# A change to a kernel

A Trainium2 kernel in raw Bass. Each change is traced through the code before it is run; then its result is given, and at the end why.

## The kernel

This version passes the check below. Parts that the changes do not touch are left out, as marked.

~~~python
from contextlib import ExitStack
import numpy as np
import concourse.bass as bass
from concourse import mybir
F32 = mybir.dt.float32
F32R = mybir.dt.float32r
BF16 = mybir.dt.bfloat16
I32 = mybir.dt.int32
U32 = mybir.dt.uint32
ALU = mybir.AluOpType
ACT = mybir.ActivationFunctionType
AX_X = mybir.AxisListType.X
P = 128
EPS = 1e-5
FLOOR = 0.25
ds = bass.ds
def product(pe, out, l_hi, l_lo, r_hi, r_lo, first=True, last=True):
    pe.matmul(out, l_hi, r_hi, start=first, stop=False)
    pe.matmul(out, l_hi, r_lo, start=False, stop=False)
    return pe.matmul(out, l_lo, r_hi, start=False, stop=last)
# ... lines 21 to 23 left out
def attention_phase(nc, d, x, cT_in, wmod, wqkv, wo, mask):
    NB, S, H = x.shape
    D = P
    HC = H // P
    NT = S // P
    NBLK = S // 512
    GQ = 256
# ... lines 31 to 34 left out
    with ExitStack() as ctx:
        sb = lambda n, s, t: ctx.enter_context(nc.sbuf_tensor(n, s, t))
        sem = lambda n: ctx.enter_context(nc.semaphore(n))
        bank = [ctx.enter_context(nc.psum_tensor(f"a_bank{i}", [P, 512], F32)) for i in range(8)]
        s_bank, t_bank, o_bank = bank[0:4], bank[4:6], bank[6:8]
        rows, ident = d.mod_rows, d.ident
        X = sb("X", [P, 2, NT, H], F32)
# ... lines 42 to 53 left out
        mv = sb("mv", [P, NT, 2], F32)
        veps = sb("veps", [P, NT], F32)
        rstd = sb("rstd", [P, NT], F32)
# ... lines 57 to 68 left out
        flat = prob[:, :, :].rearrange("p a s -> p (a s)")
        wmod_sb = flat[:, 0:HC * 6 * H].rearrange("p (k n) -> p k n", k=HC)
        w_raw = flat[:, HC * 6 * H:HC * (6 * H + 3 * D)].rearrange("p (k n) -> p k n", k=HC)
# ... lines 72 to 84 left out
        x_loaded = sem("x_loaded")
# ... lines 86 to 88 left out
        w_split = sem("w_split")
# ... lines 90 to 94 left out
        mv_done = sem("mv_done")
        veps_done = sem("veps_done")
        rstd_done = sem("rstd_done")
# ... lines 98 to 379 left out
            def aggregate(n):
                hold(dve, d, stats_done, NT * n + NT)
                for t in range(NT):
                    dve.bn_aggr(mv[:, t, :], stats[:, t, :]).then_inc(mv_done, 1)
            def normalise(n, buffer):
                dve.wait_ge(rstd_done, n + 1)
                for t in range(NT):
                    dve.tensor_scalar(xhat[:, t, :], X[:, buffer, t, :], mv[:, t, 0:1], rstd[:, t:t + 1],
                                      ALU.subtract, ALU.mult).then_inc(xhat_done, 1)
# ... lines 389 to 502 left out
def inside(n, count):
    return not isinstance(n, int) or 0 <= n < count
def split_weights(eng, raw, hi, lo, done, n):
# ... lines 506 to 512 stand in the diff
    sem = lambda n: ctx.enter_context(nc.semaphore(f"{tag}_{n}"))
# ... lines 514 to 520 stand in the diff
    f.xT_mm, f.xT_hi_done, f.xT_lo_done = sem("xT_mm"), sem("xT_hi_done"), sem("xT_lo_done")
    f.gate_mm, f.up_mm, f.silu_done, f.prod_done = sem("gate_mm"), sem("up_mm"), sem("silu_done"), sem("prod_done")
    f.aT_mm, f.aT_hi_done, f.aT_lo_done = sem("aT_mm"), sem("aT_hi_done"), sem("aT_lo_done")
    f.y_mm, f.y_out, f.rows_ready = sem("y_mm"), sem("y_out"), sem("rows_ready")
    flat = lambda t, par: t[:, par, :, :].rearrange("p c t -> p (c t)")
    def pe_turn_rows(pe, m, par, rows):
# ... lines 527 to 533 stand in the diff
        pe.wait_ge(f.prod_done, m + 1)
        if inside(m - 1, count):
            pe.wait_ge(f.aT_lo_done, m)
# ... lines 537 to 549 stand in the diff
            pe.wait_ge(f.y_out, m - 1)
        hi, lo = weights[2]
        for c in range(IC):
            mm = product(pe, f.y_bank[par][:, 0:H], aT_hi[:, par, c, :], aT_lo[:, par, c, :], hi(c), lo(c),
                         c == 0, c == IC - 1)
# ... lines 555 to 561 stand in the diff
    def act_silu(act, m, par):
        act.wait_ge(f.gate_mm, m + 1)
# ... lines 564 to 570 stand in the diff
        dve.tensor_tensor(flat(aT_lo, par), a_bank[:, 0:I], flat(aT_hi, par).bitcast(F32),
                          ALU.subtract).then_inc(f.aT_lo_done, 1)
    def dve_products(dve, m, par):
        dve.wait_ge(f.silu_done, m + 1)
        dve.wait_ge(f.up_mm, m + 1)
        dve.tensor_tensor(prod[:, par, :], silu_g[:, par, :], u_bank[:, 0:I], ALU.mult).then_inc(f.prod_done, 1)
    f.pe_turn_rows, f.pe_turn_products, f.pe_gate_up, f.pe_down = pe_turn_rows, pe_turn_products, pe_gate_up, pe_down
    f.act_rows_high, f.act_products_high, f.act_silu = act_rows_high, act_products_high, act_silu
# ... lines 579 to 591 stand in the diff
    HC, IC = H // P, I // P
    E = d.E
# ... lines 594 to 605 stand in the diff
        su_hi, su_lo = sb("su_hi", [P, HC, I], F32R), sb("su_lo", [P, HC, I], F32R)
        sd_hi, sd_lo = sb("sd_hi", [P, IC, H], F32R), sb("sd_lo", [P, IC, H], F32R)
# ... lines 608 to 637 stand in the diff
        route, rank_mm, placed = sem("route"), sem("rank_mm"), sem("placed")
        sent = [sem(f"sent{g}") for g in range(len(d.groups) - 1)]
        z_v = x1.rearrange("(b t p) h -> b p t h", p=P, t=TB)
        block = ctx.enter_context(nc.Block())
# ... lines 642 to 647 stand in the diff
            peeled = 4 if g == 0 else 2
            for n in range(first, first + peeled):
# ... lines 650 to 785 stand in the diff
                                  ALU.mult).then_inc(f.y_out, 1)
            def shared_out(m, par):
# ... lines 788 to 877 stand in the diff
    IC = I // P
    NBLK = d.blocks
    W = HC * I
    with ExitStack() as ctx:
        sb = lambda n, s, t: ctx.enter_context(nc.sbuf_tensor(n, s, t))
        sem = lambda n: ctx.enter_context(nc.semaphore(n))
        f = gated_blocks(ctx, nc, d, "e", NBLK, H, I)
        w_raw = sb("e_w_raw", [P, 3 * W], F32)
# ... lines 886 to 890 left out
        count = sb("count", [P, E], F32)
# ... lines 892 to 897 left out
        shift = sb("shift", [P, E + 1], F32)
# ... lines 899 to 908 left out
        w_loaded, w_split = sem("e_w_loaded"), sem("e_w_split")
        zeroed, padded, moving = sem("zeroed"), sem("padded"), sem("moving")
        plan, last_sent = sem("plan"), sem("last_sent")
# ... lines 912 to 917 left out
        half = lambda m, par: m // 2 if isinstance(m, int) else (m - par) // 2
        def steps(eng, step):
# ... lines 920 to 931 left out
        def _(sp):
            for m, src in enumerate((gate_w, up_w, down_w)):
                sp.dma_start(w_raw[:, W * m:W * m + W], src[0].rearrange("p a b -> p (a b)")).then_inc(first_loaded, 16)
            sp.wait_ge(zeroed, 2)
            sp.dma_start(d.x_rows[d.spare_row:d.spare_row + P * E, :].rearrange("(e p) h -> p e h", p=P),
                         zeros[:].unsqueeze(1).to_broadcast([P, E, H])).then_inc(padded, 16)
            sp.wait_ge(free_known, 1)
            for e in range(E):
                row = sp.value_load(free_i[0:1, e:e + 1], min_val=0, max_val=d.all_rows - P)
# ... lines 941 to 947 stand in the diff
            def store(m, par):
                sp.wait_ge(f.y_out, m + 1)
                rows = slice(P * m, P * m + P) if isinstance(m, int) else ds(P * m, P)
                sp.dma_start(d.y_rows[rows, :], y[:, par, :]).then_inc(y_stored[par], 16)
            def step(n, par):
                if inside(n + 2, NBLK):
                    hold(sp, d, f.xT_mm, n + 1)
                    load(n + 2, par)
                if inside(n - 2, NBLK):
                    store(n - 2, par)
# ... lines 958 to 1001 left out
            def step(n, par):
                if inside(n - 2, NBLK):
                    output(n - 2, par)
                if inside(n - 1, NBLK):
                    f.act_products_high(act, n - 1, 1 - par)
                if inside(n + 1, NBLK):
                    f.act_rows_high(act, n + 1, 1 - par)
                f.act_silu(act, n, par)
# ... lines 1010 to 1023 left out
            def step(n, par):
                if par == 0:
                    who[:] = experts(n // 2 if isinstance(n, int) else half(n, 0))
                e = who[2 + par]
                if inside(n - 2, NBLK):
                    f.pe_down(pe, n - 2, par, weights(who[par]))
                if inside(n - 1, NBLK):
                    f.pe_turn_products(pe, n - 1, 1 - par)
                if inside(n + 1, NBLK):
                    turn_rows(n + 1, 1 - par)
                pe.wait_ge(w_split, 2 * e + 2)
                f.pe_gate_up(pe, n, par, weights(e))
# ... lines 1036 to 1047 left out
        def _(dve):
            p = [0]
            def op(ins):
                ins.then_inc(plan, 1)
                p[0] += 1
                dve.wait_ge(plan, p[0])
# ... lines 1054 to 1089 left out
            def step(n, par):
                if inside(n - 1, NBLK):
                    f.dve_products_low(dve, n - 1, 1 - par)
                if inside(n + 1, NBLK):
                    f.dve_rows_low(dve, n + 1, 1 - par)
                f.dve_products(dve, n, par)
# ... lines 1096 to 1098 left out
def last_phase(nc, d, shared_gate, shared_up, shared_down, out):
    H = out.shape[3]
    I = shared_gate.shape[2]
    HC, IC = H // P, I // P
    NT, TB = d.NT, d.NT // d.NB
    EARLY = TB * d.early
    LATE = NT - EARLY
    DEPTH = 4
    with ExitStack() as ctx:
        sb = lambda n, s, t: ctx.enter_context(nc.sbuf_tensor(n, s, t))
        sem = lambda n: ctx.enter_context(nc.semaphore(n))
# ... lines 1110 to 1112 left out
        g_raw, g_hi, g_lo = (matrix("l_g_" + n, HC, I, t) for n, t in (("raw", F32), ("hi", F32R), ("lo", F32R)))
        u_raw, u_hi, u_lo = (matrix("l_u_" + n, HC, I, t) for n, t in (("raw", F32), ("hi", F32R), ("lo", F32R)))
        w_raw, w_hi, w_lo = (matrix("l_d_" + n, IC, H, t) for n, t in (("raw", F32), ("hi", F32R), ("lo", F32R)))
        y1, y2 = sb("y1", [P, 2, DEPTH, H], F32), sb("y2", [P, 2, DEPTH, H], F32)
        first = sb("first", [P, 2, 2, H], F32)
# ... lines 1118 to 1130 stand in the diff
        stored = sem("stored")
        weights = ((g_raw, g_hi, g_lo), (u_raw, u_hi, u_lo), (w_raw, w_hi, w_lo))
        block = ctx.enter_context(nc.Block())
        def tile(g, i):
            return EARLY * g + i
# ... lines 1136 to 1150 left out
        def _(sp):
            for n, src in enumerate((shared_gate, shared_up, shared_down)):
                sp.dma_start(weights[n][0][:], src).then_inc(w_loaded[n], 16)
            for i in range(LATE // 4):
                for g in range(2):
                    n = tile(g, 4 * i)
                    sp.wait_ge(out_done[g], 4 * i + 4)
                    sp.dma_start(out[n // TB, :, n % TB:n % TB + 4, :], d.Z[:, n:n + 4, :]).then_inc(stored, 16)
            sp.wait_ge(stored, 16 * (NT // 4))
        @block.scalar
        def _(act):
            def normalise(i):
                if i >= 2:
# ... lines 1164 to 1170 stand in the diff
                    act.wait_ge(both_done[g], i - 1)
# ... lines 1172 to 1178 stand in the diff
                act.wait_ge(w_loaded[n], 16)
                act.activation(hi[:], raw[:], ACT.Copy).then_inc(w_high, 1)
            f.act_rows_high(act, 0, 0)
            for i in range(LATE):
# ... lines 1183 to 1196 left out
        def _(pe):
            columns = [(lambda c: g_hi[:, c, :], lambda c: g_lo[:, c, :]),
                       (lambda c: u_hi[:, c, :], lambda c: u_lo[:, c, :]),
                       (lambda c: w_hi[:, c, :], lambda c: w_lo[:, c, :])]
            def step(i, par):
                if inside(i - 2, LATE):
                    f.pe_down(pe, i - 2, par, columns)
                if inside(i - 1, LATE):
                    f.pe_turn_products(pe, i - 1, 1 - par)
                if inside(i + 1, LATE):
                    f.pe_turn_rows(pe, i + 1, 1 - par, h[:, 1 - par, :])
                f.pe_gate_up(pe, i, par, columns)
# ... lines 1209 to 1221 left out
        def _(dve):
            def scale(i):
                row = d.mod_rows[:, tile(1, i) // TB, 2 * H:3 * H]
                dve.wait_ge(norm_done, i + 1)
                dve.tensor_tensor(scaled[:, i % 2, :], norm[:, i % 2, :], row, ALU.mult).then_inc(scaled_done, 1)
            def shift(i):
                row = d.mod_rows[:, tile(1, i) // TB, H:2 * H]
                dve.wait_ge(scaled_done, i + 1)
                if i >= 2:
                    dve.wait_ge(f.xT_mm, i - 1)
                dve.tensor_tensor(h[:, i % 2, :], scaled[:, i % 2, :], row, ALU.add).then_inc(f.rows_ready, 1)
# ... lines 1233 to 1238 left out
            def add_shared(i):
                dve.wait_ge(both_done[1], i + 1)
                dve.wait_ge(f.y_mm, i + 1)
                dve.tensor_tensor(with_shared[:, i % 2, :], f.y_bank[i % 2][:, 0:H], both[:, 1, i % 2, :],
                                  ALU.add).then_inc(f.y_out, 1)
            def gate(g, i):
# ... lines 1245 to 1248 left out
                src = with_shared[:, i % 2, :] if g else both[:, 0, i % 2, :]
                dve.tensor_tensor(gated[:, g, i % 2, :], src, gate_row(tile(g, i)), ALU.mult).then_inc(gated_done[g], 1)
            def output(g, i):
# ... lines 1252 to 1259 stand in the diff
            for n, (raw, hi, lo) in enumerate(weights):
                dve.wait_ge(w_high, n + 1)
                dve.tensor_tensor(lo[:], raw[:], hi[:].bitcast(F32), ALU.subtract).then_inc(w_split, 1)
            f.dve_rows_low(dve, 0, 0)
            for i in range(LATE):
# ... lines 1265 to 1304 left out
    d.before = sb("before", [P, P], BF16)
    d.ones = sb("ones", [P, P], BF16)
    d.codes = sb("codes", [P, E], F32)
# ... lines 1308 to 1332 left out
def layer(nc, x, mask, cT_in, wmod, wqkv, wo, shared_gate, shared_up, shared_down, router_w, router_bias,
          gate_w, up_w, down_w, out):
    d = Namespace()
    NB, S, H = x.shape
    E = router_w.shape[2]
    T = NB * S
    TOP = 2
    d.NB, d.NT, d.E = NB, T // P, E
# ... lines 1341 to 1345 left out
    d.x1 = nc.dram_tensor("x1", (T, H), F32, kind="Internal").ap()
    d.x_rows = nc.dram_tensor("x_rows", (d.all_rows, H), F32, kind="Internal").ap()
    d.y_rows = nc.dram_tensor("y_rows", (d.blocks * P, H), F32, kind="Internal").ap()
    with ExitStack() as ctx:
        sb = lambda n, s, t: ctx.enter_context(nc.sbuf_tensor(n, s, t))
        sem = lambda n: ctx.enter_context(nc.semaphore(n))
# ... lines 1352 to 1360 stand in the diff
        d.score = sb("score", [P, TOP, T // P], F32)
        d.s_gate = sem("s_gate")
# ... lines 1363 to 1365 left out
        constants(nc, d, sb, sem, E, d.blocks)
        attention_phase(nc, d, x, cT_in, wmod, wqkv, wo, mask)
# ... lines 1368 to 1374 stand in the diff
def kernel(**inputs):
    from concourse import bacc
# ... lines 1377 to 1379 left out
    H = a["wmod"].shape[0]
    E, _, I = a["ffn_gate_w"].shape
# ... lines 1382 to 1408 left out
~~~

## The check

Each version is built for the chip and then run in the instruction-level simulator with its race detector on. The run must end, and the outputs must be finite and agree with the reference within bounds. A version can fail by a data race, a semaphore race, a deadlock, NaN or inf, wrong values, a read of memory that it has not written, or a refusal by the build. The simulator fills memory that was never written with NaN and refuses most reads of bytes that still belong to an earlier tile. The race detector takes semaphore waits and drains, with what follows from them, as order. Queue order serves between TensorE's matmuls and transposes, except in the row-tile case below; on another engine it does not order a compute instruction's write after an earlier compute instruction's read, whatever the distance. It also counts as data races, when nothing orders them, two engines on one PSUM bank and 32-partition quadrant, reads included; two matmuls from different row tiles of one tiling mode into one bank and quadrant; and two Pool instructions in which different Q7 cores both read or both write the same 16 partitions, the cores being counted from each operand's start partition. A wait on an engine's compute instruction covers its earlier compute instructions. Most reads of SBUF or PSUM bytes last written under another tensor's name are refused, padding included.

## Change 1, to the kernel above

~~~diff
--- before.py
+++ after.py
@@ -506,7 +506,7 @@
     eng.tensor_copy(hi, raw).then_inc(done, 1)
     eng.wait_ge(done, n + 1)
     eng.tensor_tensor(lo, raw, hi.bitcast(F32), ALU.subtract).then_inc(done, 1)
-def gated_blocks(ctx, nc, d, tag, count, H, I):
+def gated_blocks(ctx, nc, d, tag, count, H, I, streams=1):
     HC, IC = H // P, I // P
     f = Namespace()
     sb = lambda n, s, t: ctx.enter_context(nc.sbuf_tensor(f"{tag}_{n}", s, t))
@@ -514,7 +514,7 @@
     f.bank = [ctx.enter_context(nc.psum_tensor(f"{tag}_bank{i}", [P, 512], F32)) for i in range(8)]
     g_bank, u_bank, a_bank, x_bank = f.bank[0:4]
     f.y_bank = f.bank[4:6]
-    xT_hi, xT_lo = sb("xT_hi", [P, 2, HC, P], F32R), sb("xT_lo", [P, 2, HC, P], F32R)
+    xT_hi, xT_lo = sb("xT_hi", [P, 2, streams * HC, P], F32R), sb("xT_lo", [P, 2, streams * HC, P], F32R)
     f.xT_hi, f.xT_lo = xT_hi, xT_lo
     silu_g, prod = sb("silu_g", [P, 2, I], F32), sb("prod", [P, 2, I], F32)
     aT_hi, aT_lo = sb("aT_hi", [P, 2, IC, P], F32R), sb("aT_lo", [P, 2, IC, P], F32R)
@@ -527,7 +527,7 @@
         pe.wait_ge(f.rows_ready, f.ready_at(m))
         if inside(m - 1, count):
             pe.wait_ge(f.xT_lo_done, m)
-        for c in range(HC):
+        for c in range(streams * HC):
             mm = pe.transpose(x_bank[:, P * c:P * c + P], rows[:, P * c:P * c + P], d.ident[:])
         mm.then_inc(f.xT_mm, 1)
     def pe_turn_products(pe, m, par):
@@ -537,13 +537,18 @@
         for c in range(IC):
             mm = pe.transpose(a_bank[:, P * c:P * c + P], prod[:, par, P * c:P * c + P], d.ident[:])
         mm.then_inc(f.aT_mm, 1)
-    def pe_gate_up(pe, m, par, weights):
+    def pe_gate_up(pe, m, par, weights, beside=iter(())):
         pe.wait_ge(f.xT_lo_done, m + 1)
         for out, hi, lo, done in ((g_bank, *weights[0], f.gate_mm), (u_bank, *weights[1], f.up_mm)):
             for c in range(HC):
-                mm = product(pe, out[:, 0:I], xT_hi[:, par, c, :], xT_lo[:, par, c, :], hi(c), lo(c),
-                             c == 0, c == HC - 1)
-            mm.then_inc(done, 1)
+                x_hi, x_lo = xT_hi[:, par, c, :], xT_lo[:, par, c, :]
+                for k, (l, w) in enumerate(((x_hi, hi(c)), (x_hi, lo(c)), (x_lo, hi(c)))):
+                    mm = pe.matmul(out[:, 0:I], l, w, start=(c == 0 and k == 0), stop=(c == HC - 1 and k == 2))
+                    if c == HC - 1 and k == 2:
+                        mm.then_inc(done, 1)
+                    small = next(beside, None)
+                    if small:
+                        small()
     def pe_down(pe, m, par, weights):
         pe.wait_ge(f.aT_lo_done, m + 1)
         if inside(m - 2, count):
@@ -555,7 +560,7 @@
         mm.then_inc(f.y_mm, 1)
     def act_rows_high(act, m, par):
         act.wait_ge(f.xT_mm, m + 1)
-        act.activation(flat(xT_hi, par), x_bank[:, 0:H], ACT.Copy).then_inc(f.xT_hi_done, 1)
+        act.activation(flat(xT_hi, par), x_bank[:, 0:streams * H], ACT.Copy).then_inc(f.xT_hi_done, 1)
     def act_products_high(act, m, par):
         act.wait_ge(f.aT_mm, m + 1)
         act.activation(flat(aT_hi, par), a_bank[:, 0:I], ACT.Copy).then_inc(f.aT_hi_done, 1)
@@ -564,7 +569,7 @@
         act.activation(silu_g[:, par, :], g_bank[:, 0:I], ACT.Silu).then_inc(f.silu_done, 1)
     def dve_rows_low(dve, m, par):
         dve.wait_ge(f.xT_hi_done, m + 1)
-        dve.tensor_tensor(flat(xT_lo, par), x_bank[:, 0:H], flat(xT_hi, par).bitcast(F32),
+        dve.tensor_tensor(flat(xT_lo, par), x_bank[:, 0:streams * H], flat(xT_hi, par).bitcast(F32),
                           ALU.subtract).then_inc(f.xT_lo_done, 1)
     def dve_products_low(dve, m, par):
         dve.wait_ge(f.aT_hi_done, m + 1)
@@ -579,13 +584,15 @@
     f.dve_rows_low, f.dve_products_low, f.dve_products = dve_rows_low, dve_products_low, dve_products
     return f
 def dispatch(pool, d, h_rows, g, sent):
-    TB = h_rows.shape[1]
     first, size = d.groups[g]
-    for n in range(first, first + size):
-        for k in range(2):
-            pool.indirect_dma_start(
-                d.x_rows, bass.IndirectOffsetOnAxis(ap=d.place_i[:, k, n:n + 1], axis=0),
-                h_rows[:, n % TB, :], None).then_inc(sent, 16)
+    CHUNK = h_rows.shape[2]
+    for i in range(first, first + size):
+        for half in range(2):
+            n = d.steps * half + i
+            for k in range(2):
+                pool.indirect_dma_start(
+                    d.x_rows, bass.IndirectOffsetOnAxis(ap=d.place_i[:, k, n:n + 1], axis=0),
+                    h_rows[:, half, i % CHUNK, :], None).then_inc(sent, 16)
 def shared_phase(nc, d, x1, shared_gate, shared_up, shared_down, router_w, router_bias):
     N, H = x1.shape
     I = shared_gate.shape[2]
@@ -594,12 +601,13 @@
     NB = d.NB
     NT = N // P
     TB = NT // NB
-    EARLY = TB * d.early
+    STEPS = d.steps
+    CHUNK = TB // 2
     Z, rows = d.Z, d.mod_rows
     with ExitStack() as ctx:
         sb = lambda n, s, t: ctx.enter_context(nc.sbuf_tensor(n, s, t))
         sem = lambda n: ctx.enter_context(nc.semaphore(n))
-        f = gated_blocks(ctx, nc, d, "s", NT, H, I)
+        f = gated_blocks(ctx, nc, d, "s", STEPS, H, I, streams=2)
         f.ready_at = lambda m: m + 1
         l_bank, r_bank = f.bank[6], f.bank[7]
         sg_hi, sg_lo = sb("sg_hi", [P, HC, I], F32R), sb("sg_lo", [P, HC, I], F32R)
@@ -608,30 +616,32 @@
         rw_raw = sb("rw_raw", [P, HC, E], F32)
         rw_hi, rw_lo = sb("rw_hi", [P, HC, E], F32R), sb("rw_lo", [P, HC, E], F32R)
         bias = sb("bias", [P, E], F32)
-        h_rows = [sb("h_rows", [P, TB, H], F32), d.last_rows]
-        w_raw = d.last_rows[:, :, :].rearrange("p t h -> p (t h)")
+        h_rows = [sb("h_rows", [P, 2, CHUNK, H], F32), d.last_rows]
+        w_raw = d.last_rows[:, :, :, :].rearrange("p s t h -> p (s t h)")
         raw = lambda o, a, b: w_raw[:, o:o + a * b].rearrange("p (a b) -> p a b", a=a)
         sg_raw, su_raw, sd_raw = raw(0, HC, I), raw(HC * I, HC, I), raw(2 * HC * I, IC, H)
-        h = sb("h", [P, 2, H], F32)
-        norm = sb("norm", [P, 2, H], F32)
-        scaled = sb("scaled", [P, 2, H], F32)
+        h = sb("h", [P, 2, 2, H], F32)
+        norm = sb("norm", [P, 2, 2, H], F32)
+        scaled = sb("scaled", [P, 2, 2, H], F32)
         gy = sb("gy", [P, 2, H], F32)
-        mv, rstd = d.mv, d.rstd
+        mv, rstd, offset = d.mv, d.rstd, d.offset
         veps = sb("s_veps", [P, NT], F32)
-        three = lambda n, t=F32: sb(n, [P, TB, E], t)
+        three = lambda n, t=F32: sb(n, [P, CHUNK, 2, E], t)
         logits, probs = three("logits"), three("probs")
         same, coded, pick1, rest, pick2, chosen = (three(n) for n in ("same", "coded", "pick1", "rest", "pick2", "chosen"))
         chosen_bf = three("chosen_bf", BF16)
         slot = three("slot")
-        best1, code1, best2, code2 = (sb(n, [P, TB], F32) for n in ("best1", "code1", "best2", "code2"))
-        total = sb("total", [P, TB], F32)
+        best1, code1, best2, code2 = (sb(n, [P, CHUNK, 2], F32) for n in ("best1", "code1", "best2", "code2"))
+        total = sb("total", [P, CHUNK, 2], F32)
         base = d.base
         w_loaded = [sem(f"s_w_loaded{i}") for i in range(5)]
-        x_loaded = sem("s_x_loaded")
+        x_loaded = [sem(f"s_x_loaded{b}") for b in range(NB)]
+        x_first = sem("s_x_first")
         w_high, w_split = sem("s_w_high"), sem("s_w_split")
         weights = ((rw_raw[:], rw_hi, rw_lo), (sg_raw, sg_hi, sg_lo), (su_raw, su_hi, su_lo), (sd_raw, sd_hi, sd_lo))
         WEIGHT_DMA = (0, 2, 3, 4)
         mv_done, veps_done, rstd_done = sem("s_mv_done"), sem("s_veps_done"), sem("s_rstd_done")
+        offset_done = sem("s_offset_done")
         norm_done, scaled_done, copied = sem("norm_done"), sem("scaled_done"), sem("copied")
         gy_done = sem("gy_done")
         logit_mm, logit_done, prob_done = sem("logit_mm"), sem("logit_done"), sem("prob_done")
@@ -642,6 +652,8 @@
         CHOSEN = 13
         SCORED = CHOSEN + 4
         ROUTE = SCORED + 6
+        FEW = 4
+        ORDER = [b + NB // 2 * half for b in range(NB // 2) for half in range(2)]
         def pairs(eng, g, step, behind_first=None):
             first, size = d.groups[g]
             b = first // TB
@@ -650,136 +662,180 @@
                 step(n, n % 2, b)
                 if n == first and g and behind_first:
                     behind_first(g - 1)
-            with eng.Fori(peeled // 2, size // 2 - 1) as i:
-                step(2 * i + first, 0, b)
-                step(2 * i + (first + 1), 1, b)
+            if size > peeled + 2:
+                with eng.Fori(peeled // 2, size // 2 - 1) as i:
+                    step(2 * i + first, 0, b)
+                    step(2 * i + (first + 1), 1, b)
             step(first + size - 2, 0, b)
             step(first + size - 1, 1, b)
-        def shared(n, b):
-            return 0 <= n < EARLY if isinstance(n, int) else b < d.early
         def tile(n):
             return n if isinstance(n, int) else ds(n, 1)
         def span(n):
             return slice(n, n + 1) if isinstance(n, int) else ds(n, 1)
         def batch(n, b):
             return n // TB if isinstance(n, int) else b
+        def both_halves(b, o):
+            return rows[:, b:b + NB // 2 + 1:NB // 2, o:o + H]
         @block.sync
         def _(sp):
+            for half in range(2):
+                b = NB // 2 * half
+                sp.dma_start(Z[:, TB * b:TB * b + FEW, :], z_v[b, :, 0:FEW, :]).then_inc(x_first, 16)
             for n, (dst, src) in enumerate(((rw_raw[:], router_w), (bias[:], router_bias.to_broadcast([P, E])),
                                             (sg_raw, shared_gate), (su_raw, shared_up), (sd_raw, shared_down))):
                 sp.dma_start(dst, src).then_inc(w_loaded[n], 16)
-            for b in range(NB):
-                sp.dma_start(Z[:, TB * b:TB * b + TB, :], z_v[b]).then_inc(x_loaded, 16)
-                sp.wait_ge(x_loaded, 16 * (b + 1))
+            for b in ORDER:
+                o = FEW if b % (NB // 2) == 0 else 0
+                sp.dma_start(Z[:, TB * b + o:TB * b + TB, :], z_v[b, :, o:TB, :]).then_inc(x_loaded[b], 16)
+            for b in ORDER:
+                sp.wait_ge(x_loaded[b], 16)
         @block.gpsimd
         def _(pool):
-            for b in range(NB):
+            for n, b in enumerate(ORDER):
                 tb = slice(TB * b, TB * b + TB)
-                pool.wait_ge(mv_done, TB * (b + 1))
+                pool.wait_ge(mv_done, TB * (n + 1))
                 pool.tensor_scalar(veps[:, tb], mv[:, tb, 1], EPS, None, ALU.add).then_inc(veps_done, 1)
-                pool.wait_ge(veps_done, b + 1)
+                pool.wait_ge(veps_done, n + 1)
                 pool.tensor_tensor(rstd[:, tb], veps[:, tb], d.minus_half[:], ALU.pow).then_inc(rstd_done, 1)
             for g, (first, size) in enumerate(d.groups[:-1]):
                 pool.wait_ge(placed, 2 * g + 2)
                 pool.wait_ge(copied, first + size)
-                dispatch(pool, d, h_rows[first // TB % 2], g, sent[g])
+                dispatch(pool, d, h_rows[first // CHUNK % 2], g, sent[g])
             for g, (first, size) in enumerate(d.groups[:-1]):
-                pool.wait_ge(sent[g], 32 * size)
+                pool.wait_ge(sent[g], 64 * size)
         @block.scalar
         def _(act):
+            def normalise(m, par, b):
+                if isinstance(m, int) and m == 0:
+                    act.wait_ge(x_first, 32)
+                if isinstance(m, int) and m == FEW:
+                    for k in (b, b + NB // 2):
+                        act.wait_ge(x_loaded[k], 16)
+                if isinstance(m, int) and m % TB == 0:
+                    act.wait_ge(offset_done, 2 * b + 2)
+                    if m:
+                        for k in (b, b + NB // 2):
+                            act.wait_ge(x_loaded[k], 16)
+                for half in range(2):
+                    n = m + STEPS * half
+                    if inside(m - 2, STEPS) and not half:
+                        act.wait_ge(scaled_done, m - 1)
+                    if isinstance(m, int):
+                        src, scale, shift = Z[:, n, :], rstd[:, n:n + 1], offset[:, n:n + 1]
+                    else:
+                        src, scale, shift = Z[:, ds(n, 1), :], rstd[:, ds(n, 1)], offset[:, ds(n, 1)]
+                    act.activation(norm[:, par, half, :], src, ACT.Identity, scale=scale, bias=shift
+                                   ).then_inc(norm_done, 1)
             def copy_rows(m, par, b):
                 act.wait_ge(f.rows_ready, m + 1)
-                if isinstance(m, int) and m == TB:
-                    act.wait_ge(w_split, 4)
-                if isinstance(m, int) and m % TB == 0 and b >= 2:
-                    for g, (first, size) in enumerate(d.groups):
-                        if first // TB == b - 2:
-                            act.wait_ge(sent[g], 32 * size)
-                act.activation(h_rows[b % 2][:, tile(m - TB * b), :], h[:, par, :], ACT.Copy).then_inc(copied, 1)
+                if isinstance(m, int):
+                    chunk, place = m // CHUNK, m % CHUNK
+                    if m == CHUNK:
+                        act.wait_ge(w_split, 4)
+                    if place == 0 and chunk >= 2:
+                        for g, (first, size) in enumerate(d.groups):
+                            if first // CHUNK == chunk - 2:
+                                act.wait_ge(sent[g], 64 * size)
+                else:
+                    chunk = now[0]
+                    place = m - CHUNK * chunk
+                act.activation(h_rows[chunk % 2][:, :, tile(place), :], h[:, par, :, :], ACT.Copy).then_inc(copied, 1)
             def step(n, par, b):
-                if shared(n - 1, b):
+                if inside(n + 2, STEPS):
+                    normalise(n + 2, par, batch(n + 2, b))
+                if inside(n - 1, STEPS):
                     f.act_products_high(act, n - 1, 1 - par)
-                if inside(n + 1, NT):
+                if inside(n + 1, STEPS):
                     f.act_rows_high(act, n + 1, 1 - par)
-                if shared(n, b):
-                    f.act_silu(act, n, par)
-                if inside(n + 2, NT):
+                f.act_silu(act, n, par)
+                if inside(n + 2, STEPS):
                     copy_rows(n + 2, par, batch(n + 2, b))
+            now = [0]
+            normalise(0, 0, 0)
             for n, (raw_w, hi, lo) in enumerate(weights):
                 act.wait_ge(w_loaded[WEIGHT_DMA[n]], 16)
                 act.activation(hi[:], raw_w, ACT.Copy).then_inc(w_high, 1)
+            normalise(1, 1, 0)
             copy_rows(0, 0, 0)
+            f.act_rows_high(act, 0, 0)
             copy_rows(1, 1, 0)
-            f.act_rows_high(act, 0, 0)
             for g, (first, size) in enumerate(d.groups):
+                now[0] = first // CHUNK
                 pairs(act, g, step)
                 act.wait_ge(logit_done, first + size)
-                act.activation(probs[:, first % TB:first % TB + size], logits[:, first % TB:first % TB + size],
-                               ACT.Sigmoid).then_inc(prob_done, 1)
+                own = slice(first % CHUNK, first % CHUNK + size)
+                act.activation(probs[:, own], logits[:, own], ACT.Sigmoid).then_inc(prob_done, 1)
+            f.act_products_high(act, STEPS - 1, 1)
         @block.tensor
         def _(pe):
             columns = [(lambda c: sg_hi[:, c, :], lambda c: sg_lo[:, c, :]),
                        (lambda c: su_hi[:, c, :], lambda c: su_lo[:, c, :]),
                        (lambda c: sd_hi[:, c, :], lambda c: sd_lo[:, c, :])]
             def router(n, par):
-                if inside(n - 1, NT):
+                def small(half, c, k):
+                    x = (f.xT_lo if k == 2 else f.xT_hi)[:, par, HC * half + c, :]
+                    w = (rw_lo if k == 1 else rw_hi)[:, c, :]
+                    mm = pe.matmul(l_bank[:, E * half:E * half + E], x, w, start=(c == 0 and k == 0),
+                                   stop=(c == HC - 1 and k == 2))
+                    if half == 1 and c == HC - 1 and k == 2:
+                        mm.then_inc(logit_mm, 1)
+                return iter([lambda half=half, c=c, k=k: small(half, c, k)
+                             for half in range(2) for c in range(HC) for k in range(3)])
+            def step(n, par, b):
+                if inside(n - 2, STEPS):
+                    f.pe_down(pe, n - 2, par, columns)
+                if inside(n - 1, STEPS):
+                    f.pe_turn_products(pe, n - 1, 1 - par)
+                if inside(n + 1, STEPS):
+                    f.pe_turn_rows(pe, n + 1, 1 - par, flat(h, 1 - par))
+                if inside(n - 1, STEPS):
                     pe.wait_ge(logit_done, n)
-                pe.wait_ge(f.xT_lo_done, n + 1)
-                for c in range(HC):
-                    mm = product(pe, l_bank[:, 0:E], f.xT_hi[:, par, c, :], f.xT_lo[:, par, c, :],
-                                 rw_hi[:, c, :], rw_lo[:, c, :], c == 0, c == HC - 1)
-                mm.then_inc(logit_mm, 1)
-            def step(n, par, b):
-                if shared(n - 2, b):
-                    f.pe_down(pe, n - 2, par, columns)
-                if shared(n - 1, b):
-                    f.pe_turn_products(pe, n - 1, 1 - par)
-                if inside(n + 1, NT):
-                    f.pe_turn_rows(pe, n + 1, 1 - par, h[:, 1 - par, :])
-                if shared(n, b):
-                    f.pe_gate_up(pe, n, par, columns)
-                router(n, par)
+                f.pe_gate_up(pe, n, par, columns, router(n, par))
+            flat = lambda t, par: t[:, par, :, :].rearrange("p s h -> p (s h)")
             def ranks(g):
                 first, size = d.groups[g]
                 pe.wait_ge(route, ROUTE * g + CHOSEN)
-                flat = chosen_bf[:, first % TB:first % TB + size, :].rearrange("p t e -> p (t e)")
-                W = size * E
-                pe.matmul(r_bank[:, 0:W], d.before[:], flat, start=True, stop=False)
-                for s in range(1, size):
-                    pe.matmul(r_bank[:, E * s:W], d.ones[:], flat[:, 0:W - E * s], start=False, stop=s == size - 1)
-                for t in range(size):
-                    mm = pe.matmul(r_bank[:, W:W + E], d.ones[:], flat[:, E * t:E * t + E],
-                                   start=(t == 0), stop=(t == size - 1))
+                picks = chosen_bf[:, first % CHUNK:first % CHUNK + size].rearrange("p t s e -> p (t s e)")
+                W = 2 * size * E
+                pe.matmul(r_bank[:, 0:W], d.before[:], picks, start=True, stop=False)
+                for s in range(1, 2 * size):
+                    pe.matmul(r_bank[:, E * s:W], d.ones[:], picks[:, 0:W - E * s], start=False,
+                              stop=s == 2 * size - 1)
+                for t in range(2 * size):
+                    mm = pe.matmul(r_bank[:, W:W + E], d.ones[:], picks[:, E * t:E * t + E],
+                                   start=(t == 0), stop=(t == 2 * size - 1))
                 mm.then_inc(rank_mm, 1)
-            f.pe_turn_rows(pe, 0, 0, h[:, 0, :])
+            f.pe_turn_rows(pe, 0, 0, flat(h, 0))
             pe.wait_ge(w_split, 4)
             for g in range(len(d.groups)):
                 pairs(pe, g, step, ranks)
             ranks(len(d.groups) - 1)
+            f.pe_down(pe, STEPS - 2, 0, columns)
+            f.pe_turn_products(pe, STEPS - 1, 1)
+            f.pe_down(pe, STEPS - 1, 1, columns)
         @block.vector
         def _(dve):
-            def normalise(m, par, b):
-                if isinstance(m, int) and m % TB == 0:
-                    dve.wait_ge(rstd_done, b + 1)
-                    dve.wait_ge(x_loaded, 16 * (b + 1))
-                dve.tensor_scalar(norm[:, par, :], Z[:, tile(m), :], mv[:, tile(m), 0:1], rstd[:, span(m)],
-                                  ALU.subtract, ALU.mult).then_inc(norm_done, 1)
-                dve.wait_ge(norm_done, m + 1)
-                dve.tensor_tensor(scaled[:, par, :], norm[:, par, :], rows[:, b, 2 * H:3 * H],
+            def scale(m, par, b):
+                dve.wait_ge(norm_done, 2 * m + 2)
+                dve.tensor_tensor(scaled[:, par, :, :], norm[:, par, :, :], both_halves(b, 2 * H),
                                   ALU.mult).then_inc(scaled_done, 1)
             def shift(m, par, b):
                 dve.wait_ge(scaled_done, m + 1)
-                if inside(m - 2, NT):
+                if inside(m - 2, STEPS):
                     dve.wait_ge(f.xT_mm, m - 1)
                     dve.wait_ge(copied, m - 1)
-                dve.tensor_tensor(h[:, par, :], scaled[:, par, :], rows[:, b, H:2 * H],
+                dve.tensor_tensor(h[:, par, :, :], scaled[:, par, :, :], both_halves(b, H),
                                   ALU.add).then_inc(f.rows_ready, 1)
-            def add_logits(n, b):
+            def add_logits(n):
                 if isinstance(n, int) and n == 0:
                     dve.wait_ge(w_loaded[1], 16)
                 dve.wait_ge(logit_mm, n + 1)
-                dve.tensor_tensor(logits[:, tile(n - TB * b), :], l_bank[:, 0:E], bias[:],
-                                  ALU.add).then_inc(logit_done, 1)
+                place = n % CHUNK if isinstance(n, int) else ds(n - CHUNK * now[0], 1)
+                out = logits[:, place].rearrange("p s e -> p (s e)") if isinstance(n, int) else \
+                    logits[:, place].rearrange("p o s e -> p (o s e)")
+                dve.tensor_tensor(out.rearrange("p (s e) -> p s e", s=2),
+                                  l_bank[:, 0:2 * E].rearrange("p (s e) -> p s e", s=2),
+                                  bias[:].unsqueeze(1).to_broadcast([P, 2, E]), ALU.add).then_inc(logit_done, 1)
             def gated(m, par, b):
                 dve.wait_ge(f.y_mm, m + 1)
                 dve.tensor_tensor(gy[:, par, :], f.y_bank[par][:, 0:H], rows[:, b, 3 * H:4 * H],
@@ -788,90 +844,108 @@
                 dve.wait_ge(f.y_out, m + 1)
                 dve.tensor_tensor(Z[:, tile(m), :], gy[:, par, :], Z[:, tile(m), :], ALU.add).then_inc(gy_done, 1)
             def step(n, par, b):
-                if inside(n + 2, NT):
-                    normalise(n + 2, par, batch(n + 2, b))
-                if shared(n - 2, b):
+                if inside(n + 2, STEPS):
+                    scale(n + 2, par, batch(n + 2, b))
+                if inside(n - 2, STEPS):
                     gated(n - 2, par, batch(n - 2, b))
-                if inside(n + 2, NT):
+                if inside(n + 2, STEPS):
                     shift(n + 2, par, batch(n + 2, b))
-                if shared(n - 2, b):
+                if inside(n - 2, STEPS):
                     shared_out(n - 2, par)
-                if shared(n - 1, b):
+                if inside(n - 1, STEPS):
                     f.dve_products_low(dve, n - 1, 1 - par)
-                if inside(n + 1, NT):
+                if inside(n + 1, STEPS):
                     f.dve_rows_low(dve, n + 1, 1 - par)
-                if shared(n, b):
-                    f.dve_products(dve, n, par)
-                add_logits(n, b)
+                f.dve_products(dve, n, par)
+                add_logits(n)
+            def halves(t, first, size):
+                return t.rearrange("p (s t) -> p t s", s=2)[:, first:first + size]
             def choose(g):
                 first, size = d.groups[g]
-                own = slice(first % TB, first % TB + size)
+                own = slice(first % CHUNK, first % CHUNK + size)
                 r = [ROUTE * g]
                 def op(ins):
                     ins.then_inc(route, 1)
                     r[0] += 1
                     dve.wait_ge(route, r[0])
-                wide = lambda v: v[:, own].unsqueeze(2).to_broadcast([P, size, E])
-                codes = d.codes[:].unsqueeze(1).to_broadcast([P, size, E])
+                three_d = lambda v: v[:, own].rearrange("p t s e -> p (t s) e")
+                two_d = lambda v: v[:, own].rearrange("p t s -> p (t s)")
+                wide = lambda v: two_d(v).unsqueeze(2).to_broadcast([P, 2 * size, E])
+                codes = d.codes[:].unsqueeze(1).to_broadcast([P, 2 * size, E])
                 dve.wait_ge(prob_done, g + 1)
-                op(dve.tensor_reduce(best1[:, own], probs[:, own], AX_X, ALU.max))
-                op(dve.tensor_tensor(same[:, own], probs[:, own], wide(best1), ALU.is_equal))
-                op(dve.tensor_tensor(coded[:, own], same[:, own], codes, ALU.mult))
-                op(dve.tensor_reduce(code1[:, own], coded[:, own], AX_X, ALU.max))
-                op(dve.tensor_tensor(pick1[:, own], coded[:, own], wide(code1), ALU.is_equal))
-                op(dve.scalar_tensor_tensor(out=rest[:, own], in0=pick1[:, own], scalar=-4.0, in1=probs[:, own],
+                op(dve.tensor_reduce(two_d(best1), three_d(probs), AX_X, ALU.max))
+                op(dve.tensor_tensor(three_d(same), three_d(probs), wide(best1), ALU.is_equal))
+                op(dve.tensor_tensor(three_d(coded), three_d(same), codes, ALU.mult))
+                op(dve.tensor_reduce(two_d(code1), three_d(coded), AX_X, ALU.max))
+                op(dve.tensor_tensor(three_d(pick1), three_d(coded), wide(code1), ALU.is_equal))
+                op(dve.scalar_tensor_tensor(out=three_d(rest), in0=three_d(pick1), scalar=-4.0, in1=three_d(probs),
                                             op0=ALU.mult, op1=ALU.add))
-                op(dve.tensor_reduce(best2[:, own], rest[:, own], AX_X, ALU.max))
-                op(dve.tensor_tensor(same[:, own], rest[:, own], wide(best2), ALU.is_equal))
-                op(dve.tensor_tensor(coded[:, own], same[:, own], codes, ALU.mult))
-                op(dve.tensor_reduce(code2[:, own], coded[:, own], AX_X, ALU.max))
-                op(dve.tensor_tensor(pick2[:, own], coded[:, own], wide(code2), ALU.is_equal))
-                op(dve.tensor_tensor(chosen[:, own], pick1[:, own], pick2[:, own], ALU.add))
-                op(dve.tensor_copy(chosen_bf[:, own], chosen[:, own]))
+                op(dve.tensor_reduce(two_d(best2), three_d(rest), AX_X, ALU.max))
+                op(dve.tensor_tensor(three_d(same), three_d(rest), wide(best2), ALU.is_equal))
+                op(dve.tensor_tensor(three_d(coded), three_d(same), codes, ALU.mult))
+                op(dve.tensor_reduce(two_d(code2), three_d(coded), AX_X, ALU.max))
+                op(dve.tensor_tensor(three_d(pick2), three_d(coded), wide(code2), ALU.is_equal))
+                op(dve.tensor_tensor(three_d(chosen), three_d(pick1), three_d(pick2), ALU.add))
+                op(dve.tensor_copy(three_d(chosen_bf), three_d(chosen)))
                 assert r[0] == ROUTE * g + CHOSEN
-                tb = slice(first, first + size)
-                op(dve.tensor_tensor(total[:, own], best1[:, own], best2[:, own], ALU.add))
-                op(dve.reciprocal(total[:, own], total[:, own]))
-                op(dve.tensor_tensor(d.score[:, 0, tb], best1[:, own], total[:, own], ALU.mult))
-                op(dve.tensor_tensor(d.score[:, 1, tb], best2[:, own], total[:, own], ALU.mult))
+                op(dve.tensor_tensor(two_d(total), two_d(best1), two_d(best2), ALU.add))
+                op(dve.reciprocal(two_d(total), two_d(total)))
+                for k, best in enumerate((best1, best2)):
+                    op(dve.tensor_tensor(halves(d.score[:, k, :], first, size), best[:, own], total[:, own], ALU.mult))
                 assert r[0] == ROUTE * g + SCORED
             def place(g):
                 first, size = d.groups[g]
-                own = slice(first % TB, first % TB + size)
+                own = slice(first % CHUNK, first % CHUNK + size)
                 r = [ROUTE * g + SCORED]
                 def op(ins):
                     ins.then_inc(route, 1)
                     r[0] += 1
                     dve.wait_ge(route, r[0])
-                tb = slice(first, first + size)
+                three_d = lambda v: v[:, own].rearrange("p t s e -> p (t s) e")
                 dve.wait_ge(rank_mm, g + 1)
-                W = size * E
-                op(dve.tensor_tensor(slot[:, own], r_bank[:, 0:W].rearrange("p (t e) -> p t e", e=E),
-                                     base[:, g, :].unsqueeze(1).to_broadcast([P, size, E]), ALU.add))
+                W = 2 * size * E
+                op(dve.tensor_tensor(three_d(slot), r_bank[:, 0:W].rearrange("p (t e) -> p t e", e=E),
+                                     base[:, g, :].unsqueeze(1).to_broadcast([P, 2 * size, E]), ALU.add))
                 op(dve.tensor_tensor(base[:, g + 1, :], r_bank[:, W:W + E], base[:, g, :], ALU.add))
                 for k, pick in enumerate((pick1, pick2)):
-                    op(dve.tensor_tensor(coded[:, own], slot[:, own], pick[:, own], ALU.mult))
-                    op(dve.tensor_reduce(d.place[:, k, tb], coded[:, own], AX_X, ALU.add))
-                    dve.tensor_copy(d.place_i[:, k, tb], d.place[:, k, tb]).then_inc(placed, 1)
+                    op(dve.tensor_tensor(three_d(coded), three_d(slot), three_d(pick), ALU.mult))
+                    op(dve.tensor_reduce(halves(d.place[:, k, :], first, size), coded[:, own], AX_X, ALU.add))
+                    dve.tensor_copy(halves(d.place_i[:, k, :], first, size),
+                                    halves(d.place[:, k, :], first, size)).then_inc(placed, 1)
                 assert r[0] == ROUTE * (g + 1)
             def aggregate(b):
                 for t in range(TB * b, TB * b + TB):
                     dve.bn_aggr(mv[:, t, :], d.stats1[:, t, :]).then_inc(mv_done, 1)
-            aggregate(0)
+            def offsets(n, b):
+                tb = slice(TB * b, TB * b + TB)
+                dve.wait_ge(rstd_done, n + 1)
+                dve.scalar_tensor_tensor(out=offset[:, tb], in0=mv[:, tb, 0], scalar=-1.0, in1=rstd[:, tb],
+                                         op0=ALU.mult, op1=ALU.mult).then_inc(offset_done, 1)
+            now = [0]
+            for b in ORDER:
+                aggregate(b)
             dve.tensor_copy(base[:, 0, :], d.first_row[:, 0:E]).then_inc(d.base_set, 1)
+            offsets(0, ORDER[0])
+            offsets(1, ORDER[1])
+            scale(0, 0, 0)
+            shift(0, 0, 0)
             for n, (raw_w, hi, lo) in enumerate(weights):
                 dve.wait_ge(w_high, n + 1)
                 dve.tensor_tensor(lo[:], raw_w, hi[:].bitcast(F32), ALU.subtract).then_inc(w_split, 1)
-            for n in range(2):
-                normalise(n, n, 0)
-                shift(n, n, 0)
+            scale(1, 1, 0)
+            shift(1, 1, 0)
             f.dve_rows_low(dve, 0, 0)
-            for b in range(1, NB):
-                aggregate(b)
-            for g in range(len(d.groups)):
+            for n in range(2, NB):
+                offsets(n, ORDER[n])
+            for g, (first, size) in enumerate(d.groups):
+                now[0] = first // CHUNK
                 pairs(dve, g, step, place)
                 choose(g)
             place(len(d.groups) - 1)
+            f.dve_products_low(dve, STEPS - 1, 1)
+            for n in (STEPS - 2, STEPS - 1):
+                gated(n, n % 2, n // TB)
+                shared_out(n, n % 2)
 def experts_phase(nc, d, gate_w, up_w, down_w):
     E, _, HC, I = gate_w.shape
     H = HC * P
@@ -941,7 +1015,7 @@
                 sp.dma_start(d.x_rows[ds(row, P), :], zeros[:]).then_inc(padded, 16)
             sp.wait_ge(padded, 16 * (E + 1))
             sp.wait_ge(plan, PLAN)
-            sp.wait_ge(last_sent, 32 * d.groups[-1][1])
+            sp.wait_ge(last_sent, 64 * d.groups[-1][1])
             def load(m, par):
                 row = first_row(sp, m)
                 sp.dma_start(h[:, par, :], d.x_rows[ds(row, P), :]).then_inc(h_in[par], 16)
@@ -1118,13 +1192,12 @@
         both = sb("both", [P, 2, 2, H], F32)
         with_shared = sb("with_shared", [P, 2, H], F32)
         gated = sb("l_gated", [P, 2, 2, H], F32)
-        offset = sb("offset", [P, LATE], F32)
         norm = sb("l_norm", [P, 2, H], F32)
         scaled = sb("l_scaled", [P, 2, H], F32)
         h = sb("l_h", [P, 2, H], F32)
         w_loaded = [sem(f"l_w_loaded{i}") for i in range(3)]
         w_high, w_split = sem("l_w_high"), sem("l_w_split")
-        offset_done, norm_done, scaled_done = sem("offset_done"), sem("l_norm_done"), sem("l_scaled_done")
+        norm_done, scaled_done = sem("l_norm_done"), sem("l_scaled_done")
         y_in = [[sem(f"y_in{g}_{i}") for i in range(DEPTH)] for g in range(2)]
         two = lambda n: [sem(n + "_early"), sem(n + "_late")]
         first_done, both_done, gated_done, out_done = (two(n) for n in ("first", "both", "gated", "out_done"))
@@ -1164,7 +1237,7 @@
                     act.wait_ge(scaled_done, i - 1)
                 n = tile(1, i)
                 act.activation(norm[:, i % 2, :], d.Z[:, n, :], ACT.Identity, scale=d.rstd[:, n:n + 1],
-                               bias=offset[:, i:i + 1]).then_inc(norm_done, 1)
+                               bias=d.offset[:, n:n + 1]).then_inc(norm_done, 1)
             def first_score(g, i):
                 act.wait_ge(y_in[g][i % DEPTH], 32 * (i // DEPTH) + 32)
                 if i >= 2:
@@ -1172,7 +1245,6 @@
                 n = tile(g, i)
                 act.activation(first[:, g, i % 2, :], y1[:, g, i % DEPTH, :], ACT.Copy,
                                scale=d.score[:, 0, n:n + 1]).then_inc(first_done[g], 1)
-            act.wait_ge(offset_done, 1)
             normalise(0)
             normalise(1)
             for n, (raw, hi, lo) in enumerate(weights):
@@ -1252,8 +1324,6 @@
                 n = tile(g, i)
                 dve.wait_ge(gated_done[g], i + 1)
                 dve.tensor_tensor(d.Z[:, n, :], gated[:, g, i % 2, :], d.Z[:, n, :], ALU.add).then_inc(out_done[g], 1)
-            dve.scalar_tensor_tensor(out=offset[:], in0=d.mv[:, EARLY:, 0], scalar=-1.0, in1=d.rstd[:, EARLY:],
-                                     op0=ALU.mult, op1=ALU.mult).then_inc(offset_done, 1)
             for i in range(2):
                 scale(i)
                 shift(i)
@@ -1352,9 +1422,10 @@
         d.mod_rows = sb("mod_rows", [P, NB, 4 * H], F32)
         d.stats1 = sb("stats1", [P, T // P, 6], F32)
         d.early = NB // 2
-        TB = T // P // NB
-        d.groups = [(TB * b, TB) for b in range(d.early)]
-        d.groups += [(n, TB // 2) for n in range(TB * d.early, T // P, TB // 2)]
+        d.steps = T // P // 2
+        chunk = T // P // NB // 2
+        d.groups = [(n, chunk) for n in range(0, d.steps - chunk, chunk)]
+        d.groups += [(n, chunk // 2) for n in range(d.steps - chunk, d.steps, chunk // 2)]
         d.base = sb("base", [P, len(d.groups) + 1, E], F32)
         d.place_i = sb("place_i", [P, TOP, T // P], I32)
         d.place = sb("place", [P, TOP, T // P], F32)
@@ -1368,7 +1439,8 @@
         d.Z = sb("Z", [P, T // P, H], F32)
         d.mv = sb("s_mv", [P, T // P, 2], F32)
         d.rstd = sb("s_rstd", [P, T // P], F32)
-        d.last_rows = sb("last_rows", [P, T // P // NB, H], F32)
+        d.offset = sb("s_offset", [P, T // P], F32)
+        d.last_rows = sb("last_rows", [P, 2, chunk, H], F32)
         shared_phase(nc, d, d.x1, shared_gate, shared_up, shared_down, router_w, router_bias)
         experts_phase(nc, d, gate_w, up_w, down_w)
         last_phase(nc, d, shared_gate, shared_up, shared_down, out.rearrange("b (t p) h -> b p t h", p=P))
~~~

### Trace

1. The hunks in order:
- `gated_blocks`: `streams` widens xT_hi, xT_lo and x_bank use. `pe_gate_up` inlines `product` and takes an iterator `beside`.
- `dispatch`: two halves per step, `h_rows[:, half, i % CHUNK, :]`, four DMAs per step.
- `shared_phase` declarations: count STEPS; h, norm and scaled gain a half axis; router tensors become [P, CHUNK, 2, E]; semaphores `x_loaded[b]`, `x_first`, `offset_done`.
- `pairs`: the loop is skipped for small groups.
- SP, Pool, ACT, PE, DVE: loads split, normalise moved to ACT, router interleaved, and the tail of the shared expert drained explicitly.
- `experts_phase`: `last_sent` target. `last_phase`: its own offset dropped for `d.offset`. `layer`: new groups, `d.offset`, shape of `last_rows`.

2. Sizes. NB, S and H are not printed. Two streams need 2H <= 512 columns in `x_bank`, so H = 256, HC = 2 fits exactly. The code before the change has a `b >= 2` branch; the example numbers used here are NB = 4, TB = 16: NT = 64, STEPS = 32, CHUNK = 8. Groups are (0,8), (8,8), (16,8), (24,4), (28,4).

3. Does `pairs` visit each step once? Group 0, peeled 4: n = 0..3, Fori(2,3) gives 4,5, then 6,7. Group 1, peeled 2: 8,9, Fori(1,3) gives 10..13, then 14,15. Group 3: 24,25, `size > peeled + 2` is 4 > 4, false, then 26,27. All once. A size of 2 would repeat steps, but that needs a smaller TB; `TB // 2` groups and the new guard fit chunk 8.

4. PE interleave. There are 2 * HC * 3 = 12 gate/up matmuls and 2 * HC * 3 = 12 router ones, so every `small` is consumed and the last carries `logit_mm`. Both router halves share l_bank. Does the second `start` spoil the first half? The Trainium skill's PSUM page says a first matmul clears bits over the bank, not data. Half 0's six matmuls are all issued before half 1's first, so its sum is complete. g_bank and u_bank are other banks. `pe.wait_ge(logit_done, n)` precedes the step's writes of l_bank, and `w_split >= 4` covers rw_lo. `gate_mm` and `up_mm` go on the last matmul of each group, as before.

5. xT reuse. `act_rows_high(m)` waits `xT_mm >= m+1`. PE issues `pe_turn_rows(m)` in step m-1, after `pe_gate_up(m-2)` and its router matmuls in step m-2. That covers the last readers of xT[par]. x_bank is rewritten after `xT_lo_done >= m`, and DVE's low part followed ACT's high part.

6. Loads. SP loads Z tiles 0..3 and 32..35 on `x_first` (total 32) and the rest of batches 0 and 2 from tile 4. Then batches 1 and 3. ACT waits 32 at m = 0, `x_loaded[0]` and `[2]` at m = 4, `x_loaded[1]` and `[3]` at m = 16. Are m = 4 and 16 integers? m = n+2 with n = 2 (peeled) and n = 14 (tail), so yes. Each `x_loaded[b]` has one DMA, and x_first is waited at the full sum.

7. Statistics. ORDER = 0,2,1,3. DVE aggregates in this order, Pool waits `TB * (n + 1)`, DVE `offsets(n)` waits `rstd_done >= n+1`. ACT waits `2 * b + 2`: 2 at b = 0 (batches 0,2), 4 at b = 1 (1,3). rstd is covered through the same wait. `last_phase` reads `d.offset[:, n]` for n = 32..63, written under that name by batches 2 and 3.

8. Norm, scaled, h. ACT posts two `norm_done` per m; `scale` waits 2m+2. ACT rewrites norm[par] after `scaled_done >= m-1`, i.e. scale(m-2). Does `scale(m)` overwrite scaled[par] before `shift(m-2)` has read it, on one DVE queue? In step m-3 DVE ran `dve_rows_low(m-2)`, whose wait follows ACT, PE's transpose and `rows_ready >= m-1`, which is shift(m-2). So it is ordered. For scale(2), `dve_rows_low(0)` before the loop does the same. h[par] is guarded by `xT_mm` and `copied` at m-1.

9. `both_halves(b, o)`: `b:b+3:2` gives batches b and b+2, shape [P,2,H], matching scaled. Dynamic ACT operands: `Z[:, ds(n,1), :]` has the [P,1,H] form already used; scale and bias are [P,1], legal per-partition pointers. The copied [P,2,1,H] against [P,2,H] is an analogous unit dimension; the builder's shape check is not printed.

10. h_rows. At m = 8 ACT waits `w_split >= 4` before overwriting raw weights in last_rows. At m = 16 it waits sent[0] at 512, at m = 24 sent[1] at 512. Per step 2 * 2 * 16 = 64, so counts agree. Dynamic places: group 1 loop gives m = 12..15, `now` = 1, place 4..7. The last chunk is 3, odd, hence last_rows for the experts' dispatch; 64 * 4 = 256 matches. That call is left out.

11. Deadlock at the start. DVE: aggregates, offsets, scale(0) needs ACT normalise(0), which needs offset_done 2: already posted. ACT then splits weights, normalise(1), copy(0), rows_high(0), which needs PE's first transpose, needing rows_ready 1. copy(1) needs DVE shift(1), which follows the low split; DVE's rows_low(0) needs rows_high(0), before copy(1) on ACT. No cycle. Middle, ACT step 14 waits sent[0]: place(0) is after DVE step 8, so it is reached.

12. Drain. PE after the last ranks: down(30), turn(31), down(31). ACT's `act_products_high(31)` follows its last sigmoid. DVE: place(4), products_low(31), gated 30, 31. down(30) needs aT_lo_done 31, posted in DVE step 31. down(31) needs aT_lo 32 and y_out 30, the latter posted by gated(29) in step 31. Pars 0 and 1 are right. gy reuse follows y_mm, which follows a later DVE aT_lo.

13. Router tensors. choose(g) orders itself by `route`; probs are rewritten only after later logit_done. `halves` maps (t,s) to s*32+t, which is dispatch's n. ranks uses W+E with 2*size = 16 tiles, the same width as the old 16-tile group. r_bank is rewritten after the first `CHOSEN` ops of choose(g), which follow place(g-1).

14. Space: xT grows 4 KiB, h/norm/scaled 6 KiB, offset 256 bytes. H_rows and last_rows keep their size. The full total cannot be formed from the printed lines; Z at 64 KiB, rows 16, row buffers 32 leave wide room for the rest.

15. Weighing: no ordering fault, count error or cycle was found. The riskiest new access is ACT's read of Z, rstd and offset across two halves; it closes at `act.wait_ge(offset_done, 2 * b + 2)` with the x_first and x_loaded waits. The remaining doubt is builder acceptance of the dynamic and strided operands and the unseen space total. Forecast: it passes.

Verdict before the run: it passes the check (chance of passing: 77 in 100).

### Result

The version passed the check.

## Why change 1 passed

A near version failed with a data race:

~~~text
RaceCondition: Single-core race (core 0)
READ(Z) without proper synchronization with prior op WRITE(Z) that updates s_x_loaded1 to 16, but this READ only waited on s_x_loaded1 >= 0. The prior op is SDMA packets on HWDGE queue of SP (qSPDynamicHW) engines 0,1,2,3,4,5,6,7,8,9,10,11,12,13,14,15 (#50 on engine 0).
Prior Instruction I-3417 :  SP DMACopy out=[dt.float32@Z_set+4096:[[16384, 128], [256, 16], [1, 256]]] in=[dt.float32@x1_set+524288:[[256, 128], [32768, 16], [1, 256]]] queue=qSPDynamicHW mode=Copy oob_is_err=True cce_op=AluOpType.bypass single_packet=False ant_dge_precooked=True  update:S[s_x_loaded1]+=16
[cut]
~~~

From that version to this one:

~~~diff
--- before.py
+++ after.py
@@ -742,10 +742,10 @@
                 act.activation(h_rows[chunk % 2][:, :, tile(place), :], h[:, par, :, :], ACT.Copy).then_inc(copied, 1)
             def step(n, par, b):
+                if inside(n + 2, STEPS):
+                    normalise(n + 2, par, batch(n + 2, b))
                 if inside(n - 1, STEPS):
                     f.act_products_high(act, n - 1, 1 - par)
                 if inside(n + 1, STEPS):
                     f.act_rows_high(act, n + 1, 1 - par)
-                if inside(n + 3, STEPS):
-                    normalise(n + 3, 1 - par, batch(n + 3, b))
                 f.act_silu(act, n, par)
                 if inside(n + 2, STEPS):
@@ -759,5 +759,4 @@
             copy_rows(0, 0, 0)
             f.act_rows_high(act, 0, 0)
-            normalise(2, 0, 0)
             copy_rows(1, 1, 0)
             for g, (first, size) in enumerate(d.groups):
~~~

ACT's `normalise` places its load waits only at build-time integers: `if isinstance(m, int) and m % TB == 0`, then, for nonzero `m`, `act.wait_ge(x_loaded[k], 16)` for `b` and `b + NB // 2`. A trip inside `eng.Fori` where `m` is a loop expression emits none of them.

The message fixes the sizes. The load writes `Z_set+4096` with `[256, 16]`, so H is 256, TB is 16, and it fills tiles 16 to 31, batch 1. A row of 16384 gives NT 64, so NB is 4 and STEPS is 32.

Group 1 starts at 8 with size 8: steps 8 and 9 peeled, 10 to 13 looped, 14 and 15 integers. The passing `normalise(n + 2, par, batch(n + 2, b))` reaches tile 16 from step 14, an integer, so ACT waits for both loads.

The near version called `normalise(n + 3, 1 - par, batch(n + 3, b))`. It reached tile 16 from step 13, where `m` is a loop expression, so the wait vanished. That fits `only waited on s_x_loaded1 >= 0`. The reader is cut from the message; ACT's read of `Z` is likely.

The check's rule decides: semaphore waits give order. The Trainium skill's DMA page adds that only the full 16 means the data has landed. The near version on a chip: not run.

The trace in hindsight. The forecast was right. Step 6 decided it: it asked whether `m = 4` and `m = 16` are integers and answered with `n = 2` (peeled) and `n = 14` (tail). That is the property the near version lost. Step 15 named the same read as riskiest.

Step 2 assumed NB = 4 and TB = 16 as examples, and its bound `2H <= 512` alone would not force H = 256; the message confirms all three. Step 14's "wide room" rested on an unformed total, and step 9 left the builder's shape check open; the pass settles both for this build. Step 10 rested on the experts' dispatch call, which is left out.

To carry over. When a prefetch distance changes in a partly peeled loop whose waits sit behind `isinstance(m, int)`, check that each boundary index is still produced by a peeled or tail step rather than a loop trip.
